# A change to a kernel

A Trainium2 kernel in raw Bass. Each change is traced through the code before it is run; then its result is given, and at the end why.

## The inputs

From the reference program:

~~~python
kernel_name = 'mk_xattn_ffn_d2_seqx_r4_5a370c'
~~~

The reference program's inputs, by name, type and shape:

~~~text
x: float32 [32, 128, 256]
ctx_1024: float32 [32, 128, 256]
mask_BxS_bk1: bool [32, 128]
L0_ffn_w12: float32 [8, 1024, 256]
L0_ffn_w3: float32 [8, 256, 512]
L0_ffn_gate_w: float32 [8, 256]
L1_ffn_w1: float32 [1024, 256]
L1_ffn_b1: float32 [1024]
L1_ffn_w2: float32 [256, 1024]
L1_ffn_b2: float32 [256]
~~~

## The kernel

This version passes the check below. Parts that the changes do not touch are left out, as marked.

~~~python
from contextlib import ExitStack
import concourse.bass as bass
from concourse import mybir
ALU = mybir.AluOpType
ACT = mybir.ActivationFunctionType
DT = mybir.dt
F32, F32R, F16, BF16 = DT.float32, DT.float32r, DT.float16, DT.bfloat16
I32, U32, U8 = DT.int32, DT.uint32, DT.uint8
AX_X = mybir.AxisListType.X
P = 128
T = 32
D = 256
DC = D // P
E = 8
H = 512
HC = H // P
F = 1024
FC = F // P
Q = 4
NQ = T // Q
R = 2 * Q
NR = T // R
NB = 2 * T + E - 1
REGION = T * P + P
SPARE = E * REGION
Z_ROWS = SPARE + (E - 1) * P
ZP = 14
# ... lines 28 to 34 stand in the diff
LN_EPS = 1e-5
RMS_EPS = 1e-6
QUANT_EPS = 1e-5
NEG_BIG = 1e9
Z_SCALE = 1024.0
# ... lines 40 to 46 left out
def after(eng, sem, count):
    if not (isinstance(count, int) and count <= 0):
        eng.wait_ge(sem, count)
# ... lines 50 to 55 left out
class Chain:
    def __init__(self, eng, sem, start):
        self.eng, self.sem, self.start, self.n = eng, sem, start, 0
    def post(self, ins):
        ins.then_inc(self.sem, 1)
        self.n += 1
    def join(self):
        self.eng.wait_ge(self.sem, self.start + self.n)
    def link(self, ins):
        self.post(ins)
        self.join()
def advance(sequence, n):
    for _ in range(n):
        next(sequence, None)
# ... lines 70 to 81 left out
        chain.post(dve.scalar_tensor_tensor(out=u, in0=u, scalar=-0.5, in1=v, op0=ALU.mult, op1=ALU.mult))
        yield
        chain.join()
        chain.post(dve.scalar_tensor_tensor(out=y, in0=u, scalar=1.5, in1=y, op0=ALU.add, op1=ALU.mult))
# ... lines 86 to 98 left out
    chain.post(dve.scalar_tensor_tensor(out=var, in0=a, scalar=0.25, in1=var, op0=ALU.mult, op1=ALU.add))
# ... lines 100 to 102 left out
def at_tile(step, i, k, behind):
    shift, kk = divmod(k - behind, R)
# ... lines 105 to 111 stand in the diff
    whole = ExitStack()
    with whole:
        def sbw(name, shape, dt):
            return whole.enter_context(nc.sbuf_tensor(name, shape, dt))
        def sem(name):
            return whole.enter_context(nc.semaphore(name))
        PS = whole.enter_context(nc.psum_tensor("banks", [P, 8, 512], F32))
        X1 = sbw("x_rows", [P, T, D], F32)
        ident = sbw("ident", [P, P], F32)
# ... lines 121 to 124 left out
        def sbm(name, shape, dt):
            return moe.enter_context(nc.sbuf_tensor(name, shape, dt))
        W12 = sbm("w12_parts", [P, E, 2, DC, 2 * H], F16)
        W3H = sbm("w3_high", [P, E, HC, D], F32R)
        W3L = sbm("w3_low", [P, E, HC, D], F32R)
        blk_inv = sbm("blk_inv", [P, NB], F32)
        blk_exp = sbm("blk_exp", [P, NB], I32)
        blk_row = sbm("blk_row", [P, NB], I32)
# ... lines 133 to 139 stand in the diff
        with nc.Block() as block:
            @block.sync
# ... lines 142 to 160 left out
def raw_w12(W12, w12_raw, e):
    if e == E - 1:
        return w12_raw[:, :]
    return W12[:, e + 1, :, :, :].rearrange("p a c h -> p (a c h)").bitcast(F32)
# ... lines 165 to 171 stand in the diff
    dl = sbm("gaps", [P, T], F32)
    told_in = sbm("told_in", [P, NB, 4], F32)
    blk_code = sbm("blk_code", [P, NB], F32)
    spill = sbm("spill_rows", [P, NB], F32)
    hit, aim, share = (sbm(n, [P, READ], F32) for n in ("hits", "aims", "shares"))
# ... lines 177 to 188 stand in the diff
        ones = sb("ones", [P, P])
        tri = sb("tri", [P, P])
        a1 = sb("route_work1", [P, 8, E])
        a2 = sb("route_work2", [P, 8, E])
        a3 = sb("route_work3", [P, 8, E])
        a4 = sb("route_work4", [P, 8, E])
        ones16 = sb("ones16", [P, P], F16)
        lower16 = sb("lower16", [P, P], F16)
        gT = sb("gate_T", [P, DC, E])
# ... lines 198 to 201 left out
        next_row = sb("next_rows", [P, 2, E])
        put_at = sb("places_in_regions", [P, T, 2], U32)
# ... lines 204 to 218 stand in the diff
        c1 = told[:, :, 1]
        sizes = [E * T, NB * (E + 1), NB * (E + 1), NB, NB, E, E, E]
        over, hot, hot2, be, br, n_e, nblk, bend = (
# ... lines 222 to 231 stand in the diff
        g_in, m_in = sem("gate_in"), sem("mask_in")
        ones_made, made, set_up = sem("ones_made"), sem("constants_made"), sem("set_up")
# ... lines 234 to 241 stand in the diff
        exped, told_put = sem("gap_exped"), sem("told_put")
# ... lines 243 to 251 stand in the diff
                   (26, 32, 10, 16), (32, 32, 16, 22), (32, 32, 22, 28), (32, 32, 28, 32))
        batch_step = {1: 1, 2: 4, 3: 6, 4: 12, 5: 18, 6: 24, 7: 30, 8: 34}
        spans, col_x, col_z, batch_x, batch_z = [], {}, {}, {}, {}
        n = 0
        for b, (x0, x1, z0, z1) in enumerate(batches):
# ... lines 257 to 263 left out
        x_stat_step.update({t - 14: (t, t + 1) for t in range(20, T)})
        z_step = {t: t + 7 if t < 4 else t + 9 for t in range(T - 9)}
# ... lines 266 to 281 stand in the diff
            return raw_w12(W12, w12_raw, e)
        def part12(e, part):
            return part_w12(W12, e, part)
        if True:
            def sync0(sp):
                def load_x(g):
# ... lines 288 to 295 stand in the diff
                    sp.dma_start(W3L[:, e, :, :].bitcast(F32), w3[:, e, :, :]).then_inc(w3_in if e else w3_in0, 16)
                sp.dma_start(gT[:, :, :], gate).then_inc(g_in, 16)
                sp.dma_start(mf[:, :], mask).then_inc(m_in, 16)
# ... lines 299 to 303 left out
                for s in range(T):
                    if s % 2 == 0 and s // 2 + 2 < T // 2:
# ... lines 306 to 319 stand in the diff
                _, tail = nc.values_load_multi_w_load_instructions(
                    tail_row[0:1, :], engines=(mybir.EngineType.SP,), min_val=0, max_val=SPARE - P,
                    skip_runtime_bounds_check_because="a region's first row and its count of rows, at most the number of rows")
                for e in range(E):
                    sp.dma_start(z_rows[bass.ds(tail[e], P), :], zeros).then_inc(tails, 16)
# ... lines 325 to 331 stand in the diff
                pool.wait_ge(ones_made, 2)
                pool.affine_select(out=tri[:, :], in_=ones[:, :], compare_op=ALU.is_ge, fill=0.0,
# ... lines 334 to 337 left out
                pool.tensor_copy(ident16[:, :], ident[:, :]).then_inc(made, 1)
                pool.tensor_copy(ones16[:, :], ones[:, :]).then_inc(made, 1)
# ... lines 340 to 346 left out
                iota(exp_base[:, :], [[REGION, E + 1]], 0)
# ... lines 348 to 353 stand in the diff
                pool.iota(spill[:, :], [[P, NB]], base=0, channel_multiplier=1,
                          allow_small_or_imprecise_dtypes=True).then_inc(made, 1)
                def scatter(t):
                    pool.wait_ge(put, PUT * (route_of[t] + 1))
                    pool.wait_ge(zl_made, t + 1)
                    pool.wait_ge(told_put, pieces_done[route_of[t]])
                    for k in range(2):
                        pool.indirect_dma_start(z_rows[:, :], bass.IndirectOffsetOnAxis(ap=put_at[:, t, k:k + 1], axis=0),
                                                zp[:, t % ZP, :], None).then_inc(scattered[t % ZP], 16)
                for t in range(T):
                    scatter(t)
                pool.wait_ge(w_high, PRE)
                pool.wait_ge(w_low, 3 * PRE)
                pool.sem_inc(w_ready, PRE)
                for k in range(ZP):
                    pool.wait_ge(scattered[k], 32 * len(range(k, T, ZP)))
# ... lines 370 to 373 left out
            def act0(act):
# ... lines 375 to 381 left out
                def high_w(e):
# ... lines 383 to 385 left out
                    a.activation(part12(e, 0), raw12(e), ACT.Copy, scale=wsc[:, e:e + 1]).then_inc(w_high, 1)
                    act.wait_ge(w3_in0, 16)
                    after(act, w3_in, 16 * (E - 1) if e else 0)
# ... lines 389 to 402 stand in the diff
                                 bias=nbi[:, c:c + 1]).then_inc(z_made, 1)
                def high_z(t):
# ... lines 405 to 428 stand in the diff
                    high_w(e)
            def pe0(pe):
                def scores(t):
                    after(pe, sm_made, t - 1)
                    pe.wait_ge(c_in[t // 2 % 2], 16 * (t // 4) + 16)
                    bank = PS[:, t % 2, 0:P]
                    for c in range(DC):
# ... lines 436 to 463 stand in the diff
                    pe.wait_ge(picked, PICK * (r + 1))
                    after(pe, put, PUT * r)
                    bank = PS[:, 7, 0:(tn - t0) * E]
                    pe.matmul(bank[:, 0:(t1 - t0) * E], lower16[:, :], both[:, t0:t1, :].rearrange("p t e -> p (t e)"),
                              start=True, stop=False, skip_group_check=True)
                    for t in range(t0, t1):
                        mm = pe.matmul(bank[:, (t + 1 - t0) * E:], ones16[:, :],
                                       both[:, t:t + 1, :].broadcast_to([P, t1 - t, E]),
# ... lines 472 to 493 stand in the diff
                    if t % Q == 0:
                        dve.wait_ge(rows_in[t // Q], 16)
                    v.bn_stats(stt[:, col_x[t], :], x_row(t)).then_inc(x_stat, 1)
                def mask_scores(t):
                    after(dve, qp_made, t - 1)
                    dve.wait_ge(sc_made, t + 1)
                    v.tensor_tensor(sm[:, t % 2, :], PS[:, t % 2, 0:P], tri[:, :], ALU.mult).then_inc(sm_made, 1)
# ... lines 501 to 506 stand in the diff
                def norms(b):
                    lo, hi = spans[b]
                    x0, x1, z0, z1 = batches[b]
                    if x1 > x0:
                        dve.wait_ge(x_stat, x1)
                    if z1:
                        dve.wait_ge(x1_stat, z1)
# ... lines 514 to 561 left out
                def scale():
# ... lines 563 to 575 left out
                def low_z(t):
                    dve.wait_ge(zh_made, t + 1)
                    v.tensor_tensor(zp[:, t % ZP, D // 2:D].bitcast(F16), z[:, t % 2, :], zp[:, t % ZP, 0:D // 2].bitcast(F16), ALU.subtract)\
                        .then_inc(zl_made, 1)
                def low_w(e):
                    dve.wait_ge(w_high, e + 1)
                    after(dve, w_low, 3 * e - 1 if e else 0)
                    for half in range(2):
                        cols = slice(half * 2 * H, (half + 1) * 2 * H)
                        v.scalar_tensor_tensor(out=part12(e, 1)[:, cols], in0=raw12(e)[:, cols], scalar=wsc[:, e:e + 1],
                                               in1=part12(e, 0)[:, cols], op0=ALU.mult, op1=ALU.subtract).then_inc(w_low, 1)
                    dve.wait_ge(w3_high, e + 1)
                    v.tensor_tensor(W3L[:, e, :, :], W3L[:, e, :, :].bitcast(F32), W3H[:, e, :, :].bitcast(F32),
                                    ALU.subtract).then_inc(w_low, 1)
                def choose(r):
                    t0, t1 = ROUTES[r]
                    n = t1 - t0
                    tt = slice(t0, t1)
                    ch = Chain(dve, picked, PICK * r)
                    rev = rev_e[:, :].unsqueeze(1).broadcast_to([P, n, E])
                    def over_e(a):
                        return a[:, tt].unsqueeze(2).broadcast_to([P, n, E])
                    def pick(logits, top, code, one_hot):
                        ch.join()
                        ch.post(v.tensor_reduce(top[:, tt], logits, AX_X, ALU.max))
                        yield
                        ch.join()
                        ch.post(v.tensor_tensor(a1[:, 0:n, :], logits, over_e(top), ALU.is_equal))
                        yield
                        ch.join()
                        ch.post(v.tensor_tensor(a1[:, 0:n, :], a1[:, 0:n, :], rev, ALU.mult))
                        yield
                        ch.join()
                        ch.post(v.tensor_reduce(code[:, tt], a1[:, 0:n, :], AX_X, ALU.max))
                        yield
                        ch.join()
# ... lines 612 to 623 stand in the diff
                    ch.post(v.tensor_tensor(both[:, tt, :], first[:, tt, :], second[:, tt, :], ALU.add))
                    ch.post(v.tensor_tensor(dl[:, tt], m2[:, tt], m1[:, tt], ALU.subtract))
                    assert ch.n == PICK
                def put_down(r):
                    t0, t1 = ROUTES[r]
                    n = t1 - t0
                    tt = slice(t0, t1)
                    ch = Chain(dve, put, PUT * r)
# ... lines 632 to 648 stand in the diff
                    ends = next_row[:, len(ROUTES) % 2, :]
                    dve.wait_ge(put, PUT * len(ROUTES))
# ... lines 651 to 675 left out
                v.memset(unit[:, :], 0.375).then_inc(set_up, 1)
                dve.wait_ge(set_up, 1)
                for b, (x0, x1, z0, z1) in enumerate(batches):
# ... lines 679 to 685 stand in the diff
                for t in range(Q):
# ... lines 687 to 724 stand in the diff
                for e in range(PRE):
                    low_w(e)
    st = ExitStack()
    with st:
        def sb(name, shape, dt=F32):
            return st.enter_context(nc.sbuf_tensor(name, shape, dt))
        win = sb("w12_of_block", [P, 2, 2, DC, 2 * H], F16)
# ... lines 732 to 738 left out
        win_made = sem("moe_w12_of_block")
        gh_made, gl_made, yo_made, ye_made = (sem("moe_" + n) for n in ("hidden_high", "hidden_low", "y", "ye"))
        told_got, weighed = sem("told_got"), sem("rows_weighed")
        moved_out = scattered
        w_ready, w_steps = sem("moe_experts_ready"), sem("moe_w_steps")
        MOVED = [32 * len(range(k, T, ZP)) for k in range(ZP)]
        def moved(j):
            return MOVED[j % ZP] + 16 * (j // ZP) + 16
# ... lines 747 to 751 left out
        if True:
            def sync1(sp):
                def load(j):
                    after(sp, h2_made, j - ZB + 1)
                    sp.dma_start_transpose(zturn[:, j % ZB, :, :], z_rows[bass.ds(rows[j], P), 0:D].bitcast(F16)).then_inc(z_in[j % ZB], 16)
# ... lines 757 to 764 stand in the diff
                    if j % READ == 0:
# ... lines 766 to 768 left out
            def pool1(pool):
# ... lines 770 to 784 left out
                def hand_out(j):
                    pool.wait_ge(weighed, WEIGH * (j // READ + 1))
                    pool.wait_ge(ye_made, j + 1)
                    after(pool, moved_out[j % ZP], moved(j - ZP) if j >= ZP else 0)
                    pool.indirect_dma_start(token_rows[:, :], bass.IndirectOffsetOnAxis(ap=dest[:, j:j + 1], axis=0),
# ... lines 790 to 796 stand in the diff
                    pool.wait_ge(moved_out[j % ZP], moved(j))
                pool.sem_inc(w_ready, 1)
            def pe1(pe):
# ... lines 800 to 805 left out
                def up(j, u):
                    for half, made in ((0, h1_made), (1, h2_made)):
                        for hc in range(HC):
                            at = half * H + hc * P
                            n = 0
                            for c in range(DC):
                                for zp, wp in ((0, 0), (1, 0), (0, 1)):
                                    k = zp * DC + c
                                    mm = pe.matmul(PS[:, 1 + half + 2 * u, hc * P:(hc + 1) * P],
# ... lines 815 to 817 left out
                        mm.then_inc(made, 1)
                def down(j, u, e):
# ... lines 820 to 822 left out
                    for c in range(HC):
                        for gg, w in ((gh, W3L), (gh, W3H), (gl, W3H)):
                            mm = pe.matmul(PS[:, 6 + u, 0:D], gg[:, u, c * P:(c + 1) * P],
# ... lines 826 to 829 left out
                                may_go_up(j + 2)
# ... lines 831 to 837 stand in the diff
                pe.wait_ge(w_low, 3 * PRE)
# ... lines 839 to 849 left out
            def act1(act):
# ... lines 851 to 856 left out
                def round_g(j, u):
                    after(act, yo_made, j - 1)
# ... lines 859 to 870 stand in the diff
                    u = j % 2
# ... lines 872 to 876 left out
            def dve1(dve):
                v = nc.vector
                def hold(j, u):
# ... lines 880 to 883 left out
                    v.tensor_copy(win[:, u, :, :, :].rearrange("p a c h -> p (a c h)"),
                                  W12[:, bass.ds(e[j % READ], 1), :, :, :].rearrange("p b a c h -> p (b a c h)")).then_inc(win_made, 1)
# ... lines 886 to 891 left out
                def rest_g(j, u):
                    after(dve, yo_made, j - 1)
                    dve.wait_ge(gh_made, j + 1)
                    v.tensor_tensor(gl[:, u, :], g[:, :], gh[:, u, :].bitcast(F32), ALU.subtract).then_inc(gl_made, 1)
                def weigh(b):
# ... lines 897 to 907 left out
                    ch.link(v.tensor_tensor(weight[:, cols], hit[:, 0:n], share[:, 0:n], ALU.mult))
                    assert ch.n == WEIGH
# ... lines 910 to 915 stand in the diff
                hidden(0, 0)
# ... lines 917 to 946 left out
def layer1(nc, sem, PS, X1, ident, ident16, rowmask, token_rows, cd, ctd, b1, b1_rows, b2, w1, w2, od, steps_done, x_in):
    st = ExitStack()
    with st:
        def sb(name, shape, dt=F32):
            return st.enter_context(nc.sbuf_tensor(name, shape, dt))
# ... lines 952 to 966 left out
        ones = sb("ones_ffn", [P, P])
# ... lines 968 to 984 left out
        c_in = [sem(f"c1_in{k}") for k in range(R)]
# ... lines 986 to 989 left out
        x2_own, x2_stat, norms_made, q_made = (sem("a1_" + n) for n in ("x2", "x2_stat", "norms", "q"))
# ... lines 991 to 1002 left out
        t1 = sb("x_rounded", [P, Q, D])
# ... lines 1004 to 1028 left out
        XT, BT, YS = 7, 6, (5, 0)
# ... lines 1030 to 1033 left out
        def x_row(i, k):
            return X1[:, at(i, k), :].rearrange("p a d -> p (a d)")
        if True:
# ... lines 1037 to 1217 left out
            def tensor(pe):
# ... lines 1219 to 1278 left out
                def up(t):
# ... lines 1280 to 1287 left out
                    for half in range(2):
                        mm = pe.matmul(PS[:, 1 + half, :], ialT[:, t // Q % 2, (t % Q) * P:(t % Q + 1) * P],
                                       b3[:, half * 512:(half + 1) * 512], start=False, stop=True)
                    mm.then_inc(h_made, 1)
                def turn_h(t):
# ... lines 1293 to 1297 left out
                    for c in range(FC):
                        mm = pe.transpose(PS[:, 3 + t % 2, :].bitcast(F16)[:, c * P:(c + 1) * P],
                                          low_half(t2[:, t % Q, c * P:(c + 1) * P]), ident16[:, :])
                    mm.then_inc(ht_made, 1)
                def down(t):
# ... lines 1303 to 1306 left out
                    for c in range(FC):
                        mm = pe.matmul(bank, hT[:, t % 2, c * P:(c + 1) * P], w2q[:, c, :], start=False, stop=(c == FC - 1))
                    mm.then_inc(y_made, 1)
# ... lines 1310 to 1325 left out
                        turn_h(s - 5)
            def vector(dve):
# ... lines 1328 to 1334 stand in the diff
                    dve.wait_ge(x2_own, sums_done[t])
                    v.bn_stats(stt[:, t, :], X1[:, t, :]).then_inc(x2_stat, 1)
                def norms(b):
# ... lines 1338 to 1558 left out
                for s in range(T + LATE):
# ... lines 1560 to 1582 left out
                    advance(chain_x, 1)
                    advance(chain_h, 1)
# ... lines 1585 to 1590 stand in the diff
def kernel(x, ctx_1024, mask_BxS_bk1, L0_ffn_w12, L0_ffn_w3, L0_ffn_gate_w, L1_ffn_w1, L1_ffn_b1, L1_ffn_w2, L1_ffn_b2):
    import numpy as np
    import concourse.bacc as bacc
    from concourse.bass_utils import run_bass_kernel_spmd
    nc = bacc.Bacc("TRN2", target_bir_lowering=False, num_devices=1)
    ctx = np.asarray(ctx_1024)
# ... lines 1597 to 1604 stand in the diff
        "gate": by_chunks(np.asarray(L0_ffn_gate_w)),
        "w1": by_chunks(np.asarray(L1_ffn_w1)),
        "b1": np.asarray(L1_ffn_b1),
# ... lines 1608 to 1619 left out
~~~

## The check

Each version is built for the chip and then run in the instruction-level simulator with its race detector on. The run must end, and the outputs must be finite and agree with the reference within bounds. A version can fail by a data race, a semaphore race, a deadlock, NaN or inf, wrong values, a read of memory that it has not written, or a refusal by the build. The simulator fills memory that was never written with NaN and refuses most reads of bytes that still belong to an earlier tile.

## Change 1, to the kernel above

~~~diff
--- before.py
+++ after.py
@@ -28,7 +28,7 @@
 ZW = 2 * D + 8
 PAD = NB * P
 TOKENS = PAD + 2 * T * P
-PRE = 2
+PRE = 3
 WEIGH = 7
 ZB = 4
 READ = 8
@@ -105,7 +105,7 @@
     ii = i + shift
     if not isinstance(ii, int) or 0 <= ii < NR:
         step(ii, kk)
-def build(nc, x, c_rows, c_turned, mask, w12, w3, gate, w1, b1, w2, b2, out):
+def build(nc, x, turned, c_rows, c_turned, mask, w12, w3, gate, w1, b1, w2, b2, out):
     z_rows = nc.dram_tensor("z_rows", (Z_ROWS, ZW // 2), I32, kind="Internal").ap()
     token_rows = nc.dram_tensor("rows_of_tokens", (TOKENS, D), F32, kind="Internal").ap()
     b1_rows = nc.dram_tensor("b1_part_rows", (2, F), F32, kind="Internal").ap()
@@ -133,7 +133,7 @@
         w12_raw = sbm("w12_last_in", [P, DC * 2 * H], F32)
         wsc = sbm("w12_scale", [P, E], F32)
         first_layer = layer0(nc, sem, sbm, PS, X1, ident, ident16, rowmask, W12, W3H, W3L, w12_raw, wsc, blk_exp,
-                             blk_row, blk_inv, z_rows, token_rows, x, c_turned, gate, mask, w12, w3)
+                             blk_row, blk_inv, z_rows, token_rows, x, turned, gate, mask, w12, w3)
         moe.close()
         second_layer = layer1(nc, sem, PS, X1, ident, ident16, rowmask, token_rows, c_rows, c_turned, b1, b1_rows, b2,
                               w1, w2, out, *first_layer[5:])
@@ -165,7 +165,7 @@
 def part_w12(W12, e, part):
     return W12[:, e, part, :, :].rearrange("p c h -> p (c h)")
 def layer0(nc, sem, sbm, PS, X1, ident, ident16, rowmask, W12, W3H, W3L, w12_raw, wsc, blk_exp, blk_row,
-           blk_inv, z_rows, token_rows, xd, ctd, gate, mask, w12, w3):
+           blk_inv, z_rows, token_rows, xd, turned, gate, mask, w12, w3):
     first = sbm("first", [P, T, E], F16)
     second = sbm("second", [P, T, E], F16)
     pos = sbm("places", [P, T, 2], F32)
@@ -177,12 +177,13 @@
     weight = sbm("row_weights", [P, NB], F32)
     dest = sbm("row_tokens", [P, NB], U32)
     shift = sbm("shift", [P, E + 1], F32)
+    nil = sbm("zero_rows", [P, ZW // 2], F32)
     st = ExitStack()
     with st:
         def sb(name, shape, dt=F32):
             return st.enter_context(nc.sbuf_tensor(name, shape, dt))
-        cT = sb("c_T", [P, Q, DC * P])
-        work = sb("work", [P, 7 * D + 2 * E])
+        cT = W12[:, 0, :, :, :].rearrange("p a c h -> p (a c h)").bitcast(F32).rearrange("p (q d) -> p q d", q=Q)
+        work = sb("work", [P, 7 * D + Q * E])
         stt = sb("moments_in", [P, 2 * T, 6])
         msum, mdif, var, rst, tmp, nsc, nbi, unit = (sb(n, [P, 2 * T]) for n in (
             "mean_sums", "mean_gaps", "vars", "rstds", "tmps", "norm_scales", "norm_biases", "units"))
@@ -204,15 +205,18 @@
         tail_row = sb("tail_row", [P, E], I32)
         edge_t = sb("edges", [P, T])
         blk_j = sb("block_id", [P, NB])
-        y, z, zT = (work[:, 2 * D * n:2 * D * (n + 1)].rearrange("p (u d) -> p u d", u=2) for n in range(3))
-        sm = work[:, 6 * D:7 * D].rearrange("p (u s) -> p u s", u=2)
+        y = work[:, 0:Q * (D + E)].rearrange("p (u d) -> p u d", u=Q)
+        z = work[:, Q * (D + E):Q * (D + E) + 2 * D].rearrange("p (u d) -> p u d", u=2)
+        sm = work[:, 6 * D + Q * E:7 * D + Q * E].rearrange("p (u s) -> p u s", u=2)
         zp = sb("z_parts", [P, ZP, ZW // 2], I32)
         ss = sb("square_sums", [P, 2 * E])
         tot = sb("total", [P, E])
         ti = sb("exponent", [P, E], I32)
         tj = sb("exponent_inv", [P, E], I32)
         winv = sb("w12_unscale", [P, E])
-        LG = sb("logits", [P, 8, E])
+        LG = sb("logits", [P, T, E])
+        xg = sb("x_by_gate", [P, T, E])
+        gmean = sb("gate_means", [P, E])
         both = sb("both", [P, T, E], F16)
         m1, m2, c2 = (sb(n, [P, T]) for n in ("max1", "max2", "code2"))
         told = sb("told", [P, T, 4])
@@ -222,10 +226,9 @@
             work[:, sum(sizes[:n]):sum(sizes[:n + 1])] for n in range(len(sizes)))
         over = over.rearrange("p (e t) -> p e t", e=E)
         hot, hot2 = (a.rearrange("p (j e) -> p j e", e=E + 1) for a in (hot, hot2))
-        zeros = cT[:, 0:2, :].rearrange("p a d -> p (a d)").bitcast(I32)[:, 0:ZW // 2]
+        zeros = nil[:, :].bitcast(I32)
         rows_in = [sem(f"x_in{g}") for g in range(NQ)]
-        laid_out = sem("x_laid_out")
-        LAID_OUT = 16 * (NQ + 1)
+        zeroed = sem("second_rows_zeroed")
         c_in = [sem("c_in0"), sem("c_in1")]
         w12_in = [sem(f"w12_in{e}") for e in range(E)]
         w3_in0, w3_in = sem("w3_in0"), sem("w3_in")
@@ -234,8 +237,10 @@
         x_stat, y_made, norms_made = sem("x_stat"), sem("y_made"), sem("norms_made")
         sc_made, sm_made, qp_made, x1_made, x1_stat = (sem(n) for n in (
             "scores_made", "scores_masked", "qproj_made", "x1_made", "x1_stat"))
-        z_made, zh_made, zl_made, zt_made, zt_kept, lg_made = (sem(n) for n in (
-            "z_made", "z_high_made", "z_low_made", "zt_made", "zt_kept", "logits_made"))
+        z_made, zh_made, zl_made, lg_made = (sem(n) for n in (
+            "z_made", "z_high_made", "z_low_made", "logits_made"))
+        g_summed, xg_made, xg_kept, yg_made, gap_made = (sem(n) for n in (
+            "gate_summed", "x_by_gate_made", "x_by_gate_kept", "y_by_gate_made", "gaps_scaled"))
         picked, ranked, put, tables = sem("picked"), sem("ranked"), sem("places_put"), sem("block_tables")
         scattered = [sem(f"z_scattered{k}") for k in range(ZP)]
         zeros_made, tails = sem("zeros_made"), sem("tails_zeroed")
@@ -243,9 +248,9 @@
         squared, totalled, scaled = sem("w12_squared"), sem("w12_totalled"), sem("w12_scaled")
         w_high, w3_high, w_low = sem("w12_high"), sem("w3_high"), sem("w_low")
         SCALE = 9
-        SET_UP = 9
+        SET_UP = 10
         NORM = 17
-        PICK, PUT = 14, 7
+        PICK, PUT = 13, 7
         TABLES = 18
         TAILS = 16 * (E + 1)
         batches = ((0, 4, None, None), (4, 8, None, None), (8, 16, None, None), (16, 20, 0, 4), (20, 26, 4, 10),
@@ -266,16 +271,16 @@
         z_step.update({T - 9 + n: T + n // 2 for n in range(4)})
         z_step.update({T - 5 + n: T + 2 + (n + 1) // 2 for n in range(5)})
         z_tiles = {s: [t for t in z_step if z_step[t] == s] for s in range(T + 12)}
-        ROUTES = ((0, 4), (4, 8), (8, 13), (13, 18), (18, 23), (23, 28), (28, 32))
+        ROUTES = ((0, 4), (4, 10), (10, 16), (16, 22), (22, 28), (28, 32))
+        route_end = [t1 for t0, t1 in ROUTES]
         pieces = []
         for t0, t1 in ROUTES:
             cuts = [t0] + [t for t in range(t0 + 1, t1) if t % ZP == 0] + [t1]
             pieces.append(list(zip(cuts[:-1], cuts[1:])))
         pieces_done = [sum(len(p) for p in pieces[:r + 1]) for r in range(len(ROUTES))]
         route_of = {t: r for r, (t0, t1) in enumerate(ROUTES) for t in range(t0, t1)}
-        last_z = [z_step[t1 - 1] for t0, t1 in ROUTES]
-        STEPS = last_z[-1] + 8
-        SQUARE0 = 9
+        STEPS = T + 6
+        SQUARE0 = 14
         def x_row(t):
             return X1[:, t, :]
         def raw12(e):
@@ -288,8 +293,9 @@
                     sp.dma_start(X1[:, Q * g:Q * g + Q, :], xd[:, Q * g:Q * g + Q, :]).then_inc(rows_in[g], 16)
                 def load_c(h):
                     after(sp, sc_made, 2 * h - 2)
+                    after(sp, xg_made, h - 1)
                     u = h % 2
-                    sp.dma_start(cT[:, 2 * u:2 * u + 2, :], ctd[:, 2 * h:2 * h + 2, :]).then_inc(c_in[u], 16)
+                    sp.dma_start(cT[:, 2 * u:2 * u + 2, :], turned[:, 2 * h:2 * h + 2, :]).then_inc(c_in[u], 16)
                 def load_w12(e):
                     sp.dma_start(raw12(e), w12[:, e, :]).then_inc(w12_in[e], 16)
                 def load_w3(e):
@@ -306,14 +312,9 @@
                         load_c(s // 2 + 2)
                     if s in (2, 3, 4, 5):
                         load_x(s + 2)
-                    if 4 <= s < 4 + 2 * E:
-                        (load_w3 if s % 2 else load_w12)(s // 2 - 2)
-                by_token = token_rows[PAD:, :].rearrange("(n t p) d -> p n t d", n=2, p=P)
-                for g in range(NQ):
-                    sp.wait_ge(x1_made, Q * g + Q)
-                    sp.dma_start(by_token[:, 0, Q * g:Q * g + Q, :], X1[:, Q * g:Q * g + Q, :]).then_inc(laid_out, 16)
+                    if 8 <= s < 8 + 2 * E:
+                        (load_w3 if s % 2 else load_w12)(s // 2 - 4)
                 sp.wait_ge(zeros_made, 1)
-                sp.dma_start(by_token[:, 1, :, :], cT[:, 0:1, :].broadcast_to([P, T, D])).then_inc(laid_out, 16)
                 sp.dma_start(z_rows[SPARE:, :].rearrange("(n p) d -> p n d", p=P),
                              zeros.unsqueeze(1).broadcast_to([P, E - 1, ZW // 2])).then_inc(tails, 16)
                 sp.wait_ge(tables, 2)
@@ -325,7 +326,6 @@
                 for k in range(ZP):
                     sp.wait_ge(scattered[k], 32 * len(range(k, T, ZP)))
                 sp.wait_ge(tails, TAILS)
-                sp.wait_ge(laid_out, LAID_OUT)
             def pool0(pool):
                 pool.memset(ones[:, :], 1.0).then_inc(ones_made, 1)
                 pool.memset(ident[:, :], 0.0).then_inc(ones_made, 1)
@@ -348,6 +348,7 @@
                 iota(next_row[:, 0, :], [[REGION, E]], 0)
                 iota(edge_t[:, :], [[P, T]], 0)
                 iota(blk_j[:, :], [[1, NB]], 0)
+                pool.memset(nil[:, :], 0.0).then_inc(zeros_made, 1)
                 pool.memset(told[:, :, 3], 0.0).then_inc(made, 1)
                 pool.iota(told[:, :, 0], [[P, T]], base=PAD + T * P, channel_multiplier=1,
                           allow_small_or_imprecise_dtypes=True).then_inc(made, 1)
@@ -389,14 +390,13 @@
                     a.activation(W3H[:, e, :, :].rearrange("p c d -> p (c d)"),
                                  W3L[:, e, :, :].bitcast(F32).rearrange("p c d -> p (c d)"), ACT.Copy).then_inc(w3_high, 1)
                 def make_y(t):
-                    after(act, qp_made, t - 1)
+                    after(act, qp_made, t - (Q - 1))
                     act.wait_ge(norms_made, NORM * (batch_x[t] + 1))
                     c = col_x[t]
-                    a.activation(y[:, t % 2, :], x_row(t), ACT.Identity, scale=nsc[:, c:c + 1],
+                    a.activation(y[:, t % Q, 0:D], x_row(t), ACT.Identity, scale=nsc[:, c:c + 1],
                                  bias=nbi[:, c:c + 1]).then_inc(y_made, 1)
                 def make_z(t):
                     after(act, zl_made, t - 1)
-                    after(act, zt_made, t - 1)
                     act.wait_ge(norms_made, NORM * (batch_z[t] + 1))
                     c = col_z[t]
                     a.activation(z[:, t % 2, :], x_row(t), ACT.Identity, scale=nsc[:, c:c + 1],
@@ -405,24 +405,18 @@
                     after(act, scattered[t % ZP], 32 * (t // ZP))
                     act.wait_ge(z_made, t + 1)
                     a.activation(zp[:, t % ZP, 0:D // 2].bitcast(F16), z[:, t % 2, :], ACT.Copy).then_inc(zh_made, 1)
-                def keep_zt(t):
-                    after(act, lg_made, t - 1)
-                    act.wait_ge(zt_made, t + 1)
-                    a.activation(zT[:, t % 2, :], PS[:, 4 + t % 2, 0:D], ACT.Copy).then_inc(zt_kept, 1)
                 def exp_gaps(r):
                     t0, t1 = ROUTES[r]
-                    act.wait_ge(picked, PICK * (r + 1))
+                    act.wait_ge(gap_made, r + 1)
                     a.activation(told[:, t0:t1, 2], dl[:, t0:t1], ACT.Exp).then_inc(exped, 1)
                 for s in range(STEPS):
-                    if s - 6 in last_z:
-                        exp_gaps(last_z.index(s - 6))
                     if s < T:
                         make_y(s)
                     for t in z_tiles[s]:
                         make_z(t)
                         high_z(t)
-                    for t in z_tiles.get(s - 1, ()):
-                        keep_zt(t)
+                    if s - 3 in route_end:
+                        exp_gaps(route_end.index(s - 3))
                     if SQUARE0 <= s < SQUARE0 + 2 * E:
                         square(s - SQUARE0)
                 for e in range(PRE):
@@ -436,28 +430,24 @@
                         chunk = cT[:, t % Q, c * P:(c + 1) * P]
                         pe.matmul(bank, chunk, chunk, start=(c == 0), stop=False)
                     pe.matmul(bank, ident16[:, :], ident16[:, :], start=False, stop=True).then_inc(sc_made, 1)
+                def gate_x(t):
+                    n = t // 2
+                    after(pe, xg_kept, n - 1)
+                    pe.wait_ge(c_in[n % 2], 16 * (n // 2) + 16)
+                    for u in range(2):
+                        for c in range(DC):
+                            mm = pe.matmul(PS[:, 4 + n % 2, u * E:(u + 1) * E],
+                                           cT[:, (t + u) % Q, (DC + c) * P:(DC + c + 1) * P], gT[:, c, :],
+                                           start=(c == 0), stop=(c == DC - 1))
+                    mm.then_inc(xg_made, 1)
                 def product(t):
                     after(pe, x1_made, t - 1)
+                    after(pe, lg_made, t - 1)
+                    pe.wait_ge(yg_made, t // 2 + 1)
                     pe.wait_ge(sm_made, t + 1)
                     pe.wait_ge(y_made, t + 1)
-                    pe.matmul(PS[:, 2 + t % 2, 0:D], sm[:, t % 2, :], y[:, t % 2, :], start=True, stop=True)\
+                    pe.matmul(PS[:, 2 + t % 2, 0:D + E], sm[:, t % 2, :], y[:, t % Q, :], start=True, stop=True)\
                         .then_inc(qp_made, 1)
-                def turn_z(t):
-                    after(pe, zt_kept, t - 1)
-                    pe.wait_ge(z_made, t + 1)
-                    for c in range(DC):
-                        mm = pe.transpose(PS[:, 4 + t % 2, c * P:(c + 1) * P], z[:, t % 2, c * P:(c + 1) * P], ident[:, :])
-                    mm.then_inc(zt_made, 1)
-                def logits(t):
-                    r = route_of[t]
-                    t0 = ROUTES[r][0]
-                    if t == t0 and r:
-                        pe.wait_ge(picked, PICK * (r - 1) + 1)
-                    pe.wait_ge(zt_kept, t + 1)
-                    for c in range(DC):
-                        mm = pe.matmul(PS[:, 6, (t - t0) * E:(t - t0 + 1) * E], zT[:, t % 2, c * P:(c + 1) * P],
-                                       gT[:, c, :], start=(c == 0), stop=(c == DC - 1))
-                    mm.then_inc(lg_made, 1)
                 def rank(r):
                     t0, t1 = ROUTES[r]
                     tn = t1 + 1
@@ -472,22 +462,24 @@
                                        start=False, stop=(t == t1 - 1), skip_group_check=True)
                     mm.then_inc(ranked, 1)
                 pe.wait_ge(made, 14)
+                pe.wait_ge(g_in, 16)
+                for c in range(DC):
+                    mm = pe.matmul(PS[:, 7, 0:E], ones[:, :], gT[:, c, :], start=(c == 0), stop=(c == DC - 1))
+                mm.then_inc(g_summed, 1)
                 pe.wait_ge(set_up, SET_UP)
                 for s in range(STEPS):
                     if s < T:
                         scores(s)
+                    if s < T and s % 2 == 0:
+                        gate_x(s)
                     if 1 <= s <= T:
                         product(s - 1)
-                    for t in z_tiles.get(s - 2, ()):
-                        logits(t)
-                    for t in z_tiles.get(s - 1, ()):
-                        turn_z(t)
                     if s == T + 2:
                         pe.wait_ge(sm_made, T)
                         pe.wait_ge(squared, 2 * E)
                         pe.matmul(PS[:, 0, 0:2 * E], ones[:, :], ss[:, :], start=True, stop=True).then_inc(totalled, 1)
-                    if s - 5 in last_z:
-                        rank(last_z.index(s - 5))
+                    if s - 2 in route_end:
+                        rank(route_end.index(s - 2))
             def dve0(dve):
                 v = nc.vector
                 def x_moments(t):
@@ -501,6 +493,26 @@
                 def add_product(t):
                     dve.wait_ge(qp_made, t + 1)
                     v.tensor_tensor(x_row(t), PS[:, 2 + t % 2, 0:D], x_row(t), ALU.add).then_inc(x1_made, 1)
+                def keep_xg(t):
+                    n = t // 2
+                    dve.wait_ge(xg_made, n + 1)
+                    v.tensor_copy(xg[:, t:t + 2, :], PS[:, 4 + n % 2, 0:2 * E].rearrange("p (t e) -> p t e", e=E)).then_inc(xg_kept, 1)
+                def gate_y(t):
+                    after(dve, qp_made, t - 2)
+                    dve.wait_ge(xg_kept, t // 2 + 1)
+                    dve.wait_ge(norms_made, NORM * (batch_x[t + 1] + 1))
+                    c = col_x[t]
+                    v.tensor_tensor(y[:, t % Q:t % Q + 2, D:D + E], xg[:, t:t + 2, :],
+                                    nsc[:, c:c + 2].unsqueeze(2).broadcast_to([P, 2, E]), ALU.mult).then_inc(yg_made, 1)
+                def add_logits(t):
+                    v.tensor_tensor(LG[:, t, :], PS[:, 2 + t % 2, D:D + E], xg[:, t, :], ALU.add).then_inc(lg_made, 1)
+                def scale_gaps(r):
+                    z0, z1 = ROUTES[r]
+                    b = batch_z[z0]
+                    c = col_z[z0]
+                    dve.wait_ge(picked, PICK * (r + 1))
+                    dve.wait_ge(norms_made, NORM * (b + 1))
+                    v.tensor_tensor(dl[:, z0:z1], dl[:, z0:z1], nsc[:, c:c + z1 - z0], ALU.mult).then_inc(gap_made, 1)
                 def x1_moments(t):
                     dve.wait_ge(x1_made, t + 1)
                     v.bn_stats(stt[:, col_z[t], :], x_row(t)).then_inc(x1_stat, 1)
@@ -612,12 +624,10 @@
                         ch.post(v.tensor_tensor(one_hot[:, tt, :], rev, over_e(code), ALU.is_equal))
                         yield
                     dve.wait_ge(lg_made, t1)
-                    ch.post(v.tensor_copy(LG[:, 0:n, :], PS[:, 6, 0:n * E].rearrange("p (t e) -> p t e", e=E)))
-                    yield
-                    yield from pick(LG[:, 0:n, :], m1, c1, first)
+                    yield from pick(LG[:, tt, :], m1, c1, first)
                     ch.join()
                     ch.post(v.scalar_tensor_tensor(out=a2[:, 0:n, :], in0=first[:, tt, :], scalar=-HUGE,
-                                                   in1=LG[:, 0:n, :], op0=ALU.mult, op1=ALU.add))
+                                                   in1=LG[:, tt, :], op0=ALU.mult, op1=ALU.add))
                     yield
                     yield from pick(a2[:, 0:n, :], m2, c2, second)
                     ch.join()
@@ -632,17 +642,27 @@
                     base_e = next_row[:, r % 2, :].unsqueeze(1).broadcast_to([P, n, E])
                     dve.wait_ge(ranked, r + 1)
                     ch.join()
-                    ch.link(v.tensor_tensor(a3[:, 0:n, :], PS[:, 7, 0:n * E].rearrange("p (t e) -> p t e", e=E), base_e,
+                    ch.post(v.tensor_tensor(a3[:, 0:n, :], PS[:, 7, 0:n * E].rearrange("p (t e) -> p t e", e=E), base_e,
                                             ALU.add))
+                    yield
                     for k, hot_k in enumerate((first, second)):
-                        ch.link(v.tensor_tensor(a4[:, 0:n, :], hot_k[:, tt, :], a3[:, 0:n, :], ALU.mult))
-                        ch.link(v.tensor_reduce(pos[:, tt, k], a4[:, 0:n, :], AX_X, ALU.add))
+                        ch.join()
+                        ch.post(v.tensor_tensor(a4[:, 0:n, :], hot_k[:, tt, :], a3[:, 0:n, :], ALU.mult))
+                        yield
+                        ch.join()
+                        ch.post(v.tensor_reduce(pos[:, tt, k], a4[:, 0:n, :], AX_X, ALU.add))
+                        yield
+                    ch.join()
                     ch.post(v.tensor_copy(put_at[:, tt, :], pos[:, tt, :]))
                     ch.post(v.tensor_tensor(next_row[:, (r + 1) % 2, :], PS[:, 7, n * E:(n + 1) * E], next_row[:, r % 2, :], ALU.add))
                     assert ch.n == PUT
+                def put_told(r):
                     dve.wait_ge(exped, r + 1)
                     for p0, p1 in pieces[r]:
                         slots = slice(p0 % ZP, p0 % ZP + p1 - p0)
+                        if p1 > ZP:
+                            for t in range(p0, p1):
+                                dve.wait_ge(scattered[t % ZP], 32 * (t // ZP))
                         v.tensor_copy(zp[:, slots, D:ZW // 2].bitcast(F32), told[:, p0:p1, :]).then_inc(told_put, 1)
                 def block_tables():
                     ch = Chain(dve, tables, 0)
@@ -679,7 +699,12 @@
                     if z1:
                         v.memset(unit[:, col_z[z0]:col_z[z1 - 1] + 1], 0.375 * Z_SCALE).then_inc(set_up, 1)
                 dve.wait_ge(g_in, 16)
-                v.tensor_scalar(gT[:, :, :], gT[:, :, :], 1.0 / Z_SCALE, None, ALU.mult).then_inc(set_up, 1)
+                dve.wait_ge(g_summed, 1)
+                v.tensor_scalar(gmean[:, :], PS[:, 7, 0:E], 1.0 / (D * Z_SCALE), None, ALU.mult).then_inc(set_up, 1)
+                dve.wait_ge(set_up, SET_UP - 2)
+                v.scalar_tensor_tensor(out=gT[:, :, :], in0=gT[:, :, :], scalar=1.0 / Z_SCALE,
+                                       in1=gmean[:, :].unsqueeze(1).broadcast_to([P, DC, E]), op0=ALU.mult,
+                                       op1=ALU.subtract).then_inc(set_up, 1)
                 dve.wait_ge(m_in, 16)
                 v.tensor_scalar(rowmask[:, :], mf[:, :], -NEG_BIG, NEG_BIG, ALU.mult, ALU.add).then_inc(set_up, 1)
                 dve.wait_ge(set_up, SET_UP)
@@ -687,38 +712,44 @@
                     x_moments(t)
                 advance(norms(0), NORM)
                 dve.wait_ge(made, 14)
-                norm_links = choice_links = iter(())
+                norm_links = choice_links = put_links = iter(())
+                def links():
+                    advance(norm_links, 1)
+                    advance(choice_links, 1)
+                    advance(put_links, 1)
                 for s in range(STEPS):
-                    if s in batch_step.values():
-                        norm_links = norms([b for b in batch_step if batch_step[b] == s][0])
-                    if s - 6 in last_z:
-                        put_down(last_z.index(s - 6))
-                    if s - 3 in last_z:
-                        choice_links = choose(last_z.index(s - 3))
+                    b = [b for b in batch_step if batch_step[b] == s]
+                    norm_links = norms(b[0]) if b else iter(())
+                    if s - 1 in route_end:
+                        choice_links = choose(route_end.index(s - 1))
                     if s < T:
                         mask_scores(s)
-                    advance(norm_links, 1)
-                    advance(choice_links, 1)
+                    if s - 3 in route_end:
+                        put_links = put_down(route_end.index(s - 3))
+                    links()
+                    if s < T and s % 2 == 0:
+                        keep_xg(s)
+                        links()
                     for t in range(*x_stat_step.get(s, (0, 0))):
                         x_moments(t)
-                        advance(norm_links, 1)
-                        advance(choice_links, 1)
+                        links()
+                    if s < T and s % 2 == 0:
+                        gate_y(s)
                     if 1 <= s <= T:
                         add_product(s - 1)
-                    advance(norm_links, 1)
-                    advance(choice_links, 1)
+                        links()
+                        add_logits(s - 1)
                     for t in z_tiles.get(s - 1, ()):
                         low_z(t)
-                        advance(norm_links, 1)
-                        advance(choice_links, 1)
+                        links()
                     if 2 <= s <= T + 1:
                         x1_moments(s - 2)
                     for _ in range(NORM):
-                        advance(norm_links, 1)
-                        if s - 4 in last_z or s > T:
-                            advance(choice_links, 1)
-                    if s == T:
-                        v.memset(cT[:, 0:2, :], 0.0).then_inc(zeros_made, 1)
+                        links()
+                    if s - 2 in route_end:
+                        scale_gaps(route_end.index(s - 2))
+                    if s - 3 in route_end:
+                        put_told(route_end.index(s - 3))
                     if s == T + 3:
                         scale()
                 block_tables()
@@ -757,8 +788,18 @@
                 def load_told(j):
                     sp.dma_start(told_in[:, j, :], z_rows[bass.ds(rows[j], P), D:ZW // 2].bitcast(F32)).then_inc(told_got, 16)
                 rows = []
+                by_token = token_rows[PAD:, :].rearrange("(n t p) d -> p n t d", n=2, p=P)
+                def lay_out(g):
+                    sp.dma_start(by_token[:, 0, Q * g:Q * g + Q, :], X1[:, Q * g:Q * g + Q, :]).then_inc(rows_in[g], 16)
+                sp.wait_ge(x1_made, T)
+                lay_out(0)
+                lay_out(1)
                 sp.wait_ge(tables, TABLES)
                 for j in range(NB):
+                    if 2 <= j < NQ:
+                        lay_out(j)
+                    if j == NQ:
+                        sp.dma_start(by_token[:, 1, :, :], nil[:, 0:D].unsqueeze(1).broadcast_to([P, T, D])).then_inc(zeroed, 16)
                     if j % READ == 0:
                         rows += block_values(mybir.EngineType.SP, blk_row, j, Z_ROWS - P)
                     load(j)
@@ -790,7 +831,9 @@
                                             X1[:, j % T, :], None, compute_op=ALU.add).then_inc(moved_out[j % ZP], 16)
                 for e in range(PRE, E):
                     prepare(e)
-                pool.wait_ge(laid_out, LAID_OUT)
+                for g in range(NQ):
+                    pool.wait_ge(rows_in[g], 32)
+                pool.wait_ge(zeroed, 16)
                 for j in range(NB):
                     hand_out(j)
                 for j in range(NB - ZP, NB):
@@ -831,7 +874,8 @@
                     mm.then_inc(yo_made, 1)
                 pe.wait_ge(sm_made, T)
                 pe.wait_ge(x1_made, T)
-                pe.wait_ge(zt_kept, T)
+                pe.wait_ge(lg_made, T)
+                pe.wait_ge(xg_kept, T // 2)
                 pe.wait_ge(scaled, SCALE)
                 pe.wait_ge(picked, PICK * len(ROUTES))
                 pe.wait_ge(w3_high, PRE)
@@ -859,12 +903,14 @@
                     act.wait_ge(g_made, j + 1)
                     a.activation(gh[:, u, :], g[:, :], ACT.Copy).then_inc(gh_made, 1)
                 def keep_y(j, u):
-                    after(act, moved_out[(j - T) % ZP], moved(j - T) if j >= T else 0)
+                    if j < T:
+                        act.wait_ge(rows_in[j // Q], 32)
+                    else:
+                        act.wait_ge(moved_out[(j - T) % ZP], moved(j - T))
                     act.wait_ge(weighed, WEIGH * (j // READ + 1))
                     act.wait_ge(yo_made, j + 1)
                     a.activation(X1[:, j % T, :], PS[:, 6 + u, 0:D], ACT.Copy, scale=weight[:, j:j + 1]).then_inc(ye_made, 1)
                 act.wait_ge(tables, TABLES)
-                act.wait_ge(laid_out, LAID_OUT)
                 silu(0, 0)
                 round_g(0, 0)
                 for j in range(NB):
@@ -910,6 +956,8 @@
                 e = []
                 dve.wait_ge(tables, TABLES)
                 dve.wait_ge(tails, TAILS)
+                for k in range(ZP):
+                    dve.wait_ge(scattered[k], 32 * len(range(k, T, ZP)))
                 dve.wait_ge(w_low, 3 * PRE)
                 hold(0, 0)
                 hold(1, 1)
@@ -1328,7 +1376,7 @@
                 dve.wait_ge(steps_done, E + 1)
                 v = nc.vector
                 def sum_own(t):
-                    dve.wait_ge(x_in[t // Q], 32)
+                    dve.wait_ge(x_in[t // Q], 48)
                     dve.wait_ge(r_in[t % R], 16 * (t // R) + 16)
                     v.tensor_tensor(X1[:, t, :], X1[:, t, :], rows[:, t % RB, :], ALU.add).then_inc(x2_own, 1)
                 def moments_x(t):
@@ -1585,6 +1633,8 @@
     return sync, gpsimd, scalar, tensor, vector
 def by_rows(a):
     return a.transpose(1, 0, 2)
+def by_columns(a):
+    return a.reshape(T, P, DC, P).transpose(3, 0, 2, 1).reshape(P, T, DC * P)
 def by_chunks(a):
     o, d = a.shape
     return a.reshape(o, d // P, P).transpose(2, 1, 0)
@@ -1597,8 +1647,9 @@
     w12, w3 = np.asarray(L0_ffn_w12), np.asarray(L0_ffn_w3)
     laid = {
         "x": by_rows(np.asarray(x)),
+        "ctx_and_x_turned": np.concatenate([by_columns(ctx), by_columns(np.asarray(x))], axis=2),
         "ctx_rows": by_rows(ctx),
-        "ctx_turned": ctx.reshape(T, P, DC, P).transpose(3, 0, 2, 1).reshape(P, T, DC * P),
+        "ctx_turned": by_columns(ctx),
         "mask": np.asarray(mask_BxS_bk1).astype(np.uint8).T,
         "w12": w12.reshape(E, 2 * H, DC, P).transpose(3, 0, 2, 1).reshape(P, E, DC * 2 * H),
         "w3": w3.reshape(E, D, HC, P).transpose(3, 0, 2, 1),
~~~

### Trace

1. Hunks in order.
 - `PRE` 2→3. `build`/`layer0` take `turned`.
 - `nil` is added in the `moe` scope; `cT` becomes a view of `W12[:, 0]`.
 - `work` is 7D+32 floats, `y` has four slots of D+E, `zT` is gone, `LG` and `xg` are [P,T,E], `gmean` is new.
 - Semaphores: `laid_out`, `zt_*` out; `zeroed`, `g_summed`, `xg_made`, `xg_kept`, `yg_made`, `gap_made` in.
 - `SET_UP` 10, `PICK` 13, six `ROUTES`, `STEPS` 38, `SQUARE0` 14.
 - SP: `load_c` brings 512 columns, weight loads start at s=8, the `token_rows` layout moves to `sync1`.
 - ACT: `keep_zt` out, `exp_gaps` on `gap_made`. PE: `gate_x` in banks 4/5, product N=264, gate sum in bank 7.
 - DVE: `keep_xg`, `gate_y`, `add_logits`, `scale_gaps`, generator `put_down`, `put_told`.
 - Second part: new waits on `rows_in` 32, `zeroed`, `scattered`; layer1 waits 48. Host: `by_columns`.

2. Shapes of the views. `W12[:,0]` is 2·2·1024 F16 = 8192 bytes, 2048 F32, so q=4 gives d=512. The host concatenates 256+256 columns, and dictionary order (x, turned, rows, turned ctx) fits `build`. In `work`, y is 0..1056, z 1056..1568, sm 1568..1824; total 1824. The tables need 256+639+639+71+71+24 = 1700. Everything fits.

3. Who else uses `W12[:,0]`? `raw_w12(e)` is slot e+1 or `w12_raw`, so no load lands in slot 0. The first printed writer is `high_w(0)`, scaling by `wsc`. `scale` depends on `totalled`, issued by PE at s=34 after its last `cT` read at s=31, and the Trainium skill (TensorE page) states that matmuls complete in program order. The wait on `scaled` in `high_w` and the output operand of `square` are in left-out lines, so a clash there cannot be judged.

4. `cT` reuse. `load_c(2)` writes rows 0..1 and waits `sc_made` 2 and `xg_made` 1, covering tiles 0,1. `load_c(15)` waits 28 and 14, covering tiles 26,27. `gate_x(30)` has n=15, waits `c_in[1]` ≥ 16·7+16 = 128, the eighth load. Correct.

5. Setup counts. Unit memset 1, six z batches, `gmean`: 8 = `SET_UP - 2`. The gate and rowmask bring 10. PE needs `made` 14 before `g_summed`, and DVE now needs `g_summed` during setup. Could that be a cycle? The printed `made` producers are pool operations, and the only wait printed ahead of them is on `ones_made`, so none is visible. The in-place rewrite of `gT` follows PE's read through `g_summed`; later readers wait `set_up` 10.

6. y slots. `make_y(4)` waits `qp_made` 1, freeing slot 0. `gate_y(4)` writes slots 0,1 and waits 2, freeing both. `make_y(31)` waits 28. ACT writes 0:D and DVE writes D:D+E, disjoint. `product(31)` waits `yg_made` 16, from `gate_y(30)`. Width 264 is below 512 fp32, one bank. x batches start and end on even tiles, so each pair is within one batch. Norms for tile 8 run at s=4, tile 16 at 6, tile 20 at 12, tile 26 at 18: always before `gate_y`.

7. PSUM. `product(t)` waits `x1_made` and `lg_made` ≥ t-1, so both readers of its bank have finished tile t-2. `gate_x` n waits `xg_kept` n-1, freeing bank 4+n%2. Its second group's start clears bits, not data, and the first group is finished. In bank 7, `gmean` is read before `set_up` 10, and `rank(r)` waits `PUT*r`. Each new DVE instruction has at most one PSUM input. `pe1` adds `lg_made` 32 and `xg_kept` 16 for banks 2..5; the bank 6 reader is gone with `logits`.

8. Is the logit algebra right? `gT/1024 - sum/(256·1024)` has zero sum over D, so the mean and `nbi` drop out. The product adds scores times `nsc*xg`; `xg` adds x itself. LG is x1 times centred gate over 1024, and `scale_gaps` multiplies by the z scale, which carries 1024. A positive row factor does not change the maxima. The values agree.

9. Route schedule, ends 4,10,16,22,28,32. `choose` runs at 5,11,17,23,29,33, and `add_logits(te-1)` was posted at te. Posts: 5+5+1+2 = 13. `scale_gaps` at 6,12,18,24,30,34 matches the norm batches 3..8 of the same z ranges, drained earlier in that step by 17 `links`. `rank` sits at te+2. `put_down` at te+3 posts 1+4+2 = 7, and its five yields are drained too. No `choose` overlaps it.

10. Deadlock at the tail? DVE s=35 runs `put_told(5)` near its end, waiting `exped` 6. ACT s=35 first does `make_z(28)`, `make_z(29)`, the latter needing `zl_made` 28, from `low_z(27)` earlier in DVE s=35. Then `exp_gaps(5)` needs `gap_made` 6 from s=34. It progresses. `low_z(31)` is at s=37, the last step.

11. `zp` reuse in `put_told`. Route 2 has pieces (10,14) and (14,16); the second waits `scattered[0]`, `[1]` ≥ 32. `scatter(0)` and `scatter(1)` need only route 0 and `zl_made` 2, long done by s=19. Tiles 28..31 wait 64, needing scatters 14..17, possible by s=35. `high_z` keeps its own wait.

12. Layout moved. `lay_out` runs after `x1_made` 32. `keep_y(8)` needs `rows_in[2]` 32, issued at SP j=2. Pool waits all eight groups and `zeroed` before any accumulate; SP reaches j=8 after `load(7)`, needing `h2_made` 4, which depends on no hand-out. `nil` is in the `moe` scope and still alive. Layer1's third load makes 48. Formerly `laid_out` guarded ACT; now rows j<32 wait `rows_in[j // Q]` 32, and rows j≥32 use `moved(j-T)` as before.

13. The shifted addresses of the second part: could they sit on `zp` while scatters read it? SP waited on every `scattered`, `dve1` now does too, and ACT starts from `h1_made`, behind SP's loads. Later increments of `scattered` need `weighed`, hence follow DVE's wait.

14. `PRE` = 3: pool waits `w_low` 9 before `prepare(3)` writes slot 3, the raw data of expert 2; `low_w(2)` waits `w_low` 5 before writing `W12[:,2]`. `w_ready` totals 3+5+1 = 9 = E+1. Space: `nil` adds 1040 bytes, while layer0 scratch loses 4096 for `cT` and gains about 1.9 KB. The second part's total cannot be formed.

15. Weighing: every printed access is closed by a wait. The riskiest is the `cT` alias in `W12[:, 0]`, guarded by `after(sp, xg_made, h - 1)` during streaming and by the `totalled` to `scale` path at its end; the residual doubt is the unseen `square` output. The expected result is a pass.

Verdict before the run: it passes the check (chance of passing: 80 in 100).

### Result

The version passed the check. It also gave the right result on a Trainium2 chip.

## Why change 1 passed

A near version failed with a data race:

~~~text
RaceCondition: Single-core race (core 0)
WRITE(w12_of_block) without proper synchronization with prior op READ(z_parts) that updates z_scattered0 to 96, but this WRITE only waited on z_scattered0 >= 64. The prior op is SDMA packets on SWDGE queue 0 (qPoolDynamic) engines 0,1,2,3,4,5,6,7,8,9,10,11,12,13,14,15 (#57 on engine 0).
Prior Instruction I-1807 :  PL DMACopy out=[dt.int32@z_rows_set:[[260, 34688], [1, 260]]] in=[dt.int32@z_parts_set:[[3640, 128], [1, 260]], dt.uint32@places_in_regions_set+57:[[64, 128], [1, 1]], R[Pool_last_index_1805]] queue=qPoolDynamic mode=Copy oob_is_err=True cce_op=AluOpType.bypass single_packet=False ant_dge_precooked=False  update:S[z_scattered0]+=16
[cut]
~~~

From that version to this one:

~~~diff
--- before.py
+++ after.py
@@ -957,4 +957,6 @@
                 dve.wait_ge(tables, TABLES)
                 dve.wait_ge(tails, TAILS)
+                for k in range(ZP):
+                    dve.wait_ge(scattered[k], 32 * len(range(k, T, ZP)))
                 dve.wait_ge(w_low, 3 * PRE)
                 hold(0, 0)
~~~

The weak place is the start of `dve1`. `win` opens the second scratch scope, and `hold(0, 0)` and `hold(1, 1)` write it from DVE. The message shows a write of `win` (`w12_of_block`) overlapping `zp`. The likely reason is the moved layout: if buffers are placed in order, the buffers printed ahead of `zp` took at least 16,960 bytes before, above `win`'s 16,384. The change removed `cT`'s 4,096 bytes from that scratch.

Slot 0 serves tiles 0, 14 and 28, two scatters each, so it ends at 96. The message's offset 57 into `places_in_regions` is 2·28+1, the second scatter of tile 28. The strongest wait on slot 0 that the printed `dve0` makes is the one in `put_told`, 32·(28//14) = 64. `tables`, `tails` and `w_low` report other work. Both `sync0` and `pool0` wait for the full counts, but nothing carried that to DVE.

The added `dve.wait_ge(scattered[k], 32 * len(range(k, T, ZP)))` waits for 96 on slot 0. Later increments cannot meet it early, since `hand_out` needs `weighed`, which DVE posts afterwards.

The deciding rule comes from the message, and the Trainium skill on DMA agrees: a DMA is known to be finished by its full completion count, not by a smaller one. The near version fails in the simulator; its chip run is not run.

The trace in hindsight. The forecast was right. Step 13 decided it: it asked whether the second part's buffers could lie on `zp` and closed that with the new `dve1` waits. It did not work out that DVE otherwise held only 64 of 96 on slot 0, and step 15 ranked the `cT` alias as riskier. Step 3 left the `square` output open, step 13's word on ACT and step 14's `w_ready` sum rest on left-out lines, as does step 12's 48. The pass settles these doubts for the simulator, and the chip gave the right result.

To carry over. When a change shrinks or moves buffers in a scratch scope whose space is reused, check for each engine's first write in the next scope that this engine has waited for the full count of every DMA still reading the old bytes, either itself or through a signal that follows another engine's wait for it.
